# A change to a kernel

A Trainium2 kernel in raw Bass. Each change is traced through the code before it is run; then its result is given, and at the end why.

## The inputs

From the reference program:

~~~python
kernel_name = 'mk_gnn_preln_d2_gnn_r8_6061e9'
~~~

The reference program's inputs, by name, type and shape:

~~~text
x: float32 [6250, 128]
src: int32 [106250]
dst: int32 [106250]
edge_attr_16: float32 [106250, 16]
edge_attr_32: float32 [106250, 32]
L0_gnn_W_src: float32 [128, 128]
L0_gnn_b_src: float32 [128]
L0_gnn_W_dst: float32 [128, 128]
L0_gnn_b_dst: float32 [128]
L0_gnn_W_v: float32 [128, 128]
L0_gnn_b_v: float32 [128]
L1_gnn_W_node: float32 [128, 128]
L1_gnn_fc1: float32 [32, 128]
L1_gnn_b1: float32 [128]
L1_gnn_fc2: float32 [128, 128]
L1_gnn_b2: float32 [128]
L1_gnn_fc3: float32 [128, 128]
L1_gnn_b3: float32 [128]
L1_gnn_W_sh: float32 [16, 128]
L1_gnn_aW1: float32 [160, 128]
L1_gnn_ab1: float32 [128]
L1_gnn_aW2: float32 [128, 128]
L1_gnn_ab2: float32 [128]
L1_gnn_aW3: float32 [128, 8]
L1_gnn_ab3: float32 [8]
L1_gnn_W_out: float32 [128, 128]
~~~

## The kernel

This version passes the check below. Parts that the changes do not touch are left out, as marked.

~~~python
from contextlib import ExitStack
import concourse.bass as bass
from concourse import mybir
F32 = mybir.dt.float32
BF16 = mybir.dt.bfloat16
I32 = mybir.dt.int32
ALU = mybir.AluOpType
ACT = mybir.ActivationFunctionType
AX_X = mybir.AxisListType.X
RMAX = bass.bass_isa.ReduceOp.max
RADD = bass.bass_isa.ReduceOp.add
P = 128
N = 6250
E = 106250
C = 128
NB = -(-N // P)
NBT = NB + 1
NP = NBT * P
IT = 512
TJ = IT // P
NI = (E + NB * (IT - 1)) // IT
# ... lines 22 to 28 stand in the diff
SLOPE = 0.2
# ... lines 30 to 36 stand in the diff
assert NI % U == 0 and NBT % 2 == 0 and (OFF_MAX + IT) <= EP
def item(lap, u, d=0, turn=U):
    v = u + d
    return (lap + v // turn) * turn + v % turn, v % turn, lap + v // turn
def after(i, n):
    return not isinstance(i, int) or i >= n
def ring(s, lap):
    return s % R, lap * (U // R) + s // R
def exists(i, count):
    return not isinstance(i, int) or 0 <= i < count
def hold(eng, passed, *waits):
    for sem, n in waits:
        eng.wait_ge(sem, n)
        eng.sem_inc(passed, 1)
def run_items(eng, step, turns=LAPS, turn=U):
    for lap in (-1, 0):
# ... lines 53 to 57 left out
    for lap in (turns - 1, turns):
        for u in range(turn):
            step(lap, u)
def build(nc, x, src_pad, dst_pad, ea32, ea16, w0cat, b0cat, w1cat, fc1, b1, fc2, b2, fc3, b3, w_sh,
          aw1e, ab1, aw2, ab2, aw3, ab3, w_out, out):
    top = ExitStack()
    with top:
        def sb(name, shape, dt, stack=top):
            return stack.enter_context(nc.sbuf_tensor(name, shape, dt))
        def ps(name, shape, dt=F32, stack=top):
            return stack.enter_context(nc.psum_tensor(name, shape, dt))
        def sem(name, stack=top):
            return stack.enter_context(nc.semaphore(name))
        sp_passed = sem("sp_passed")
        pool_passed = sem("pool_passed")
# ... lines 73 to 80 stand in the diff
        dst_d = [dram(f"dst{l}_d", [NP, 3 * C], BF16) for l in range(2)]
        ea_d = dram("ea_d", [3 * EA, EP], BF16)
        sh_d = dram("sh_d", [3 * SH, EP], BF16)
        msg_d = dram("msg_d", [NI, P, TJ * C], F32)
        ident = sb("ident", [P, P], F32)
        iota_row = sb("iota_row", [P, P], F32)
# ... lines 87 to 92 stand in the diff
        big = sb("big", [P, NBT * 2 * C + NI * TJ * HEADS // 4], F32)
        acc0 = big[:, 0:NBT * 2 * C]
# ... lines 95 to 99 left out
        def norm_vector(eng, chain, source, to_act, from_act, stats, target, relu):
            def link(ins):
                chain[1] += 1
                ins.then_inc(chain[0], 1)
                eng.wait_ge(chain[0], chain[1])
# ... lines 105 to 112 left out
            nc.vector.tensor_scalar(var, var, 1.0 / C, EPS, ALU.mult, ALU.add).then_inc(to_act, 1)
# ... lines 114 to 123 left out
        def index_pass():
            st = ExitStack()
# ... lines 126 to 138 stand in the diff
                first = sb("first", [P, NBT], F32, st)
# ... lines 140 to 145 left out
                s_in = sem("ip_in", st)
                s_const = sem("ip_const", st)
                s_chain = sem("ip_chain", st)
                s_rows = sem("ip_rows", st)
# ... lines 150 to 152 left out
                s_out = sem("ip_out", st)
                s_items = sem("ip_items", st)
                s_back = sem("ip_back", st)
# ... lines 156 to 167 stand in the diff
                            sp.dma_start(base_d[g * P:(g + 1) * P].rearrange("(p k) -> p k", k=1),
                                         base[:, g:g + 1]).then_inc(s_items, 16)
                        sp.wait_ge(s_items, 64)
# ... lines 171 to 177 stand in the diff
                        pool.wait_ge(s_const, 1)
                        nc.gpsimd.affine_select(out=ident[:, :], in_=ident[:, :], compare_op=ALU.not_equal, fill=1.0,
# ... lines 180 to 192 left out
                    def _(dve):
                        chain = [0]
                        def link(ins):
# ... lines 196 to 211 stand in the diff
                            nc.vector.tensor_scalar(junk[:, :], here_f[:, :], float(P * b), 0.0, ALU.is_lt,
                                                    ALU.add, accum_out=count[:, b:b + 1]).then_inc(s_count, 1)
# ... lines 214 to 227 left out
                        for g in range(2):
# ... lines 229 to 236 left out
                            link(nc.vector.scalar_tensor_tensor(out=off, in0=me, scalar=float(IT), in1=off,
                                                                op0=ALU.mult, op1=ALU.add))
                            link(nc.vector.tensor_scalar(table[:, g, 0:1], off, float(OFF_MAX), None, ALU.min))
# ... lines 240 to 245 stand in the diff
            for a, d, k in ((ea32, ea_d, EA), (ea16, sh_d, SH)):
# ... lines 247 to 310 left out
        def node_tables(layer, w_dram, bias_dram):
            st = ExitStack()
            with st:
                pre = f"n{layer}_"
                wcat = sb(pre + "wcat", [P, 3 * C], F32, st)
                bias = sb(pre + "bias", [P, 3 * C], F32, st)
# ... lines 317 to 338 left out
                with nc.Block() as block:
# ... lines 340 to 348 left out
                        def step(lap, u):
                            i, s, _ = item(lap, u, 0, 2)
                            if not exists(i, NBT):
                                return
                            sp.wait_ge(s_row, i + 1)
                            sp.dma_start(rows_d[layer][bass.ds(i * P, P), :], row[:, s, 0:2 * C]).then_inc(s_store[s], 16)
                            sp.wait_ge(s_split, i + 1)
                            sp.dma_start(dst_d[layer][bass.ds(i * P, P), :], split[:, s, :]).then_inc(s_store[s], 16)
# ... lines 357 to 380 left out
                        def step(lap, u):
                            i, s, _ = item(lap, u, 0, 2)
                            if not exists(i, NBT):
                                return
                            if after(i, 2):
                                pool.wait_ge(s_tp, i - 1)
                            nc.gpsimd.tensor_copy(h_b[:, s, :], H[:, bass.ds(i, 1), :].rearrange("p n c -> p (n c)")).then_inc(s_hb, 1)
# ... lines 388 to 401 left out
                    def _(dve):
# ... lines 403 to 429 left out
                        def step(lap, u):
# ... lines 431 to 445 left out
                            nc.vector.tensor_tensor(rest[:, s, :], part, hi, ALU.subtract).then_inc(s_step, 1)
# ... lines 447 to 449 left out
                            nc.vector.tensor_tensor(lo, rest[:, s, :], mid, ALU.subtract).then_inc(s_split, 1)
                        run_items(dve, step, NBT // 2, 2)
        def layer0_edges():
            st = ExitStack()
            with st:
# ... lines 455 to 502 stand in the diff
                    @block.sync
                    def _(sp):
                        def indices(lap, u, d):
                            i, s, lp = item(lap, u, d)
                            if not exists(i, NI):
                                return
                            off = sp.value_load(items_row[0:1, bass.ds(i * 4, 1)], min_val=0, max_val=OFF_MAX)
                            g, gl = ring(s, lp)
                            if after(i, U):
                                hold(sp, sp_passed, (gat[g], 16 * TJ * (gl + 1 - U // R)))
                            sp.dma_start(sidx[s][:, :], src_pad[bass.ds(off, IT)].rearrange("(p j) -> p j", j=TJ)).then_inc(ldi[s], 16)
                        def rows(lap, u, d):
                            i, s, lp = item(lap, u, d)
# ... lines 516 to 518 left out
                            off = sp.value_load(items_row[0:1, bass.ds(i * 4, 1)], min_val=0, max_val=OFF_MAX)
                            row = sp.value_load(items_row[0:1, bass.ds(i * 4 + 1, 1)], min_val=0, max_val=NB * P)
# ... lines 521 to 555 stand in the diff
                                    out=G[:, g, j, :], out_offset=None, in_=rows_d[0][:, :],
# ... lines 557 to 563 stand in the diff
                        def front(lap, u, d):
                            i, s, lp = item(lap, u, d)
                            if not exists(i, NI):
                                return
# ... lines 568 to 574 stand in the diff
                            av = A[b][:, :].rearrange("p (e j) -> p j e", j=TJ)
                            for j in range(TJ):
                                nc.tensor.matmul(av[:, j, :], G[:, g, j, 0:C], ident[:, :], is_transpose=True,
                                                 start=(j == 0), stop=False, skip_group_check=True)
                            for k in range(3):
# ... lines 580 to 773 stand in the diff
                sidx = [sb(f"l1_sidx{k}", [P, TJ], I32, st) for k in range(U)]
                G = sb("l1_G", [P, R, TJ, 2 * C], F32, st)
                lo_t = sb("l1_lo", [P, R, IT], BF16, st)
# ... lines 777 to 779 left out
                oht = sb("l1_oht", [P, R, IT], BF16, st)
# ... lines 781 to 804 left out
                SC = ps("l1_SC", [P, TJ, C], F32, st)
                SP_ = ps("l1_SHP", [P, TJ, C], F32, st)
                LG = ps("l1_LG", [P, TJ, HEADS], F32, st)
# ... lines 808 to 832 left out
                with nc.Block() as block:
                    @block.sync
                    def _(sp):
# ... lines 836 to 853 left out
                        def indices(lap, u, d):
# ... lines 855 to 861 left out
                            sp.dma_start(sidx[s][:, :], src_pad[bass.ds(off, IT)].rearrange("(p j) -> p j", j=TJ)).then_inc(ldi[s], 16)
                        def rows(lap, u, d):
# ... lines 864 to 867 left out
                            off = sp.value_load(items_row[0:1, bass.ds(i * 4, 1)], min_val=0, max_val=OFF_MAX)
                            row = sp.value_load(items_row[0:1, bass.ds(i * 4 + 1, 1)], min_val=0, max_val=NB * P)
                            if after(i, R):
                                hold(sp, sp_passed,
# ... lines 872 to 878 stand in the diff
                                sp.dma_start(t[3 * n:4 * n, g, :], d[0:n, bass.ds(off, IT)]).then_inc(ld[g], 16)
                        def step(lap, u):
                            indices(lap, u, 4)
                            rows(lap, u, 0)
# ... lines 883 to 972 left out
                        def step(lap, u):
                            first(lap, u, 2)
                            second(lap, u, 1)
                            third(lap, u, 0)
# ... lines 977 to 1006 left out
                        def step(lap, u):
                            silu(lap, u, 2, h1p, h1s, h2p, h1_t, H1, 0)
                            silu(lap, u, 2, a1p, a1s, a2p, a1_t, A1, 1)
                            silu(lap, u, 1, h2p, h2s, sc_ready, h2_t, H2, 2)
                            silu(lap, u, 1, a2p, a2s, lg_ready, a2_t, A2, 3)
                            message(lap, u, -1)
                            keep(lap, u, -2)
# ... lines 1014 to 1017 left out
                    def _(dve):
                        done = 0
                        def link(ins):
                            nonlocal done
                            done += 1
                            ins.then_inc(s_cut, 1)
                            dve.wait_ge(s_cut, done)
# ... lines 1025 to 1035 left out
                        def onehot(lap, u, d):
                            i, s, lp = item(lap, u, d)
                            if not exists(i, NI):
                                return
                            g, gl = ring(s, lp)
# ... lines 1041 to 1047 stand in the diff
                            if not exists(i, NI):
                                return
                            b = s % 2
                            g, gl = ring(s, lp)
                            dve.wait_ge(gat[g], 16 * TJ * (gl + 1))
# ... lines 1053 to 1055 left out
                            nc.vector.tensor_tensor(pre_t[:, b, :, :], G[:, g, :, 0:C], SC[:, :, :], ALU.mult).then_inc(t_done, 1)
                            dve.wait_ge(t_done, i + 1)
                            dve.wait_ge(sh_ready, i + 1)
                            nc.vector.tensor_tensor(pre_t[:, b, :, :], pre_t[:, b, :, :], SP_[:, :, :], ALU.add).then_inc(pre_ready, 1)
# ... lines 1060 to 1063 left out
                        def step(lap, u):
                            onehot(lap, u, 3)
                            message(lap, u, 0)
# ... lines 1067 to 1139 left out
                        def link(ins):
                            chain[0] += 1
                            ins.then_inc(s_chain, 1)
                            dve.wait_ge(s_chain, chain[0])
# ... lines 1144 to 1184 left out
                        def step(lap, u):
                            weigh(lap, u, 1)
                            add(lap, u, 0)
# ... lines 1188 to 1237 left out
                        def step(lap, u):
                            i, s, _ = item(lap, u, 0, 2)
                            if not exists(i, NBT):
                                return
                            if after(i, 2):
                                pool.wait_ge(s_tp, i - 1)
                            nc.gpsimd.tensor_copy(a_b[:, s, :], acc1[:, bass.ds(i * C, C)]).then_inc(s_ab, 1)
# ... lines 1245 to 1259 left out
                        def step(lap, u):
                            i, s, _ = item(lap, u, 0, 2)
                            if not exists(i, NBT):
                                return
                            dve.wait_ge(s_pp, i + 1)
                            mine = H[:, bass.ds(i, 1), :].rearrange("p n c -> p (n c)")
                            nc.vector.tensor_tensor(mine, mine, pp[s][:, :], ALU.add).then_inc(s_sum, 1)
# ... lines 1267 to 1285 left out
    def pad(a, shape, at, fill=0):
# ... lines 1287 to 1292 left out
    dst_pad = pad(dst, (EP + 2,), (1,), NO_NODE)
    dst_pad[0] = -1
# ... lines 1295 to 1318 left out
~~~

## The check

Each version is built for the chip and then run in the instruction-level simulator with its race detector on. The run must end, and the outputs must be finite and agree with the reference within bounds. A version can fail by a data race, a semaphore race, a deadlock, NaN or inf, wrong values, a read of memory that it has not written, or a refusal by the build. The simulator fills memory that was never written with NaN and refuses most reads of bytes that still belong to an earlier tile. The race detector takes semaphore waits and drains, with what follows from them, as order. Queue order serves between TensorE's matmuls and transposes, except in the row-tile case below; on another engine it does not order a compute instruction's write after an earlier compute instruction's read, whatever the distance. It also counts as data races, when nothing orders them, two engines on one PSUM bank and 32-partition quadrant, reads included; two matmuls from different row tiles of one tiling mode into one bank and quadrant; and two Pool instructions in which different Q7 cores both read or both write the same 16 partitions, the cores being counted from each operand's start partition. A wait on an engine's compute instruction covers its earlier compute instructions. Most reads of SBUF or PSUM bytes last written under another tensor's name are refused, padding included.

## Change 1, to the kernel above

~~~diff
--- before.py
+++ after.py
@@ -22,7 +22,6 @@
 OFF_MAX = -(-E // IT) * IT
 EQ = -(-(OFF_MAX + IT) // P)
 EP = EQ * P
-SEL_DVE = 3
 HEADS = 8
 EA = 32
 SH = 16
@@ -30,7 +29,7 @@
 EPS = 1e-5
 FAR = -3.0e38
 NO_NODE = 8191
-OFF_RANGE = 16384.0
+CODE = (127 + 7) * P
 U = 8
 R = 4
 LAPS = NI // U
@@ -73,8 +72,7 @@
         def dram(name, shape, dt):
             return nc.dram_tensor(name, shape, dt).ap()
         pen_d = dram("pen_d", [EP], BF16)
-        low_d = dram("low_d", [EP], BF16)
-        pair_d = dram("pair_d", [EP, 2], F32)
+        code_d = dram("code_d", [EP], BF16)
         items_d = dram("items_d", [NI, 4], I32)
         base_d = dram("base_d", [NI], F32)
         rows_d = [dram(f"rows{l}_d", [NP, 2 * C], F32) for l in range(2)]
@@ -87,6 +85,8 @@
         iota_col = sb("iota_col", [P, 2], F32)
         items_row = sb("items_row", [1, NI * 4], I32)
         base_bc = sb("base_bc", [P, NI], F32)
+        mine_bc = sb("mine_bc", [P, NI], F32)
+        ident_b = sb("ident_b", [P, P], BF16)
         local = sb("local", [P, NI * TJ], F32)
         X = sb("X", [P, NBT, C], F32)
         H = sb("H", [P, NBT, C], F32)
@@ -126,13 +126,13 @@
             with st:
                 before = sb("before", [P, EQ], I32, st)
                 here = sb("here", [P, EQ], I32, st)
-                behind = sb("behind", [P, EQ], I32, st)
                 here_f = sb("here_f", [P, EQ], F32, st)
                 flag = sb("flag", [P, EQ], F32, st)
                 pen = sb("pen", [P, EQ], BF16, st)
-                low_i = sb("low_i", [P, EQ], I32, st)
-                low = sb("low", [P, EQ], BF16, st)
-                pair = sb("pair", [P, EQ, 2], F32, st)
+                code_i = sb("code_i", [P, EQ], I32, st)
+                code = sb("code", [P, EQ], BF16, st)
+                mine_f = sb("mine_f", [P, NI], F32, st)
+                mine_i = sb("mine_i", [P, NI], I32, st)
                 junk = sb("junk", [P, EQ], BF16, st)
                 count = sb("count", [P, NBT], F32, st)
                 ones = sb("ones", [P, P], F32, st)
@@ -156,12 +156,11 @@
                 with nc.Block() as block:
                     @block.sync
                     def _(sp):
-                        for k, t in enumerate((before, here, behind)):
+                        for k, t in enumerate((before, here)):
                             sp.dma_start(t[:, :], dst_pad[k:k + EP].rearrange("(p q) -> p q", q=EQ)).then_inc(s_in, 16)
-                        sp.wait_ge(s_rows, 3)
+                        sp.wait_ge(s_rows, 2)
                         sp.dma_start(pen_d.rearrange("(p q) -> p q", q=EQ), pen[:, :]).then_inc(s_out, 16)
-                        sp.dma_start(low_d.rearrange("(p q) -> p q", q=EQ), low[:, :]).then_inc(s_out, 16)
-                        sp.dma_start(pair_d.rearrange("(p q) k -> p q k", q=EQ), pair[:, :, :]).then_inc(s_out, 16)
+                        sp.dma_start(code_d.rearrange("(p q) -> p q", q=EQ), code[:, :]).then_inc(s_out, 16)
                         sp.wait_ge(s_table, 2)
                         for g in range(2):
                             sp.dma_start(items_d[g * P:(g + 1) * P, :], table[:, g, :]).then_inc(s_items, 16)
@@ -171,7 +170,7 @@
                         sp.dma_start(items_row[:, :], items_d.rearrange("(a i) k -> a (i k)", a=1)).then_inc(s_back, 16)
                         sp.dma_start(base_bc[:, :], base_d.partition_broadcast(P)).then_inc(s_back, 16)
                         sp.wait_ge(s_back, 32)
-                        sp.wait_ge(s_out, 48)
+                        sp.wait_ge(s_out, 32)
                     @block.gpsimd
                     def _(pool):
                         nc.gpsimd.memset(ident[:, :], 0.0).then_inc(s_const, 1)
@@ -196,16 +195,13 @@
                             chain[0] += 1
                             ins.then_inc(s_chain, 1)
                             dve.wait_ge(s_chain, chain[0])
-                        dve.wait_ge(s_in, 48)
+                        dve.wait_ge(s_in, 32)
                         link(nc.vector.tensor_tensor(flag[:, :], here[:, :], before[:, :], ALU.not_equal))
                         nc.vector.tensor_scalar(pen[:, :], flag[:, :], FAR, None, ALU.mult).then_inc(s_rows, 1)
-                        link(nc.vector.tensor_scalar(low_i[:, :], here[:, :], P - 1, None, ALU.bitwise_and))
-                        nc.vector.tensor_copy(low[:, :], low_i[:, :]).then_inc(s_rows, 1)
+                        link(nc.vector.tensor_scalar(code_i[:, :], here[:, :], float(CODE), None, ALU.add))
+                        link(nc.vector.tensor_scalar(code_i[:, :], code_i[:, :], 16, None, ALU.logical_shift_left))
+                        nc.vector.tensor_copy(code[:, :], code_i[:, :].bitcast(F32)).then_inc(s_rows, 1)
                         link(nc.vector.tensor_copy(here_f[:, :], here[:, :]))
-                        nc.vector.tensor_copy(pair[:, :, 0], here_f[:, :])
-                        link(nc.vector.tensor_tensor(flag[:, :], here[:, :], behind[:, :], ALU.is_equal))
-                        nc.vector.scalar_tensor_tensor(out=pair[:, :, 1], in0=flag[:, :], scalar=OFF_RANGE,
-                                                       in1=here_f[:, :], op0=ALU.mult, op1=ALU.add).then_inc(s_rows, 1)
                         for b in range(NBT):
                             if b:
                                 dve.wait_ge(s_count, b)
@@ -240,6 +236,13 @@
                             link(nc.vector.tensor_scalar(table[:, g, 1:2], nb, float(P), None, ALU.mult))
                             link(nc.vector.tensor_scalar(table[:, g, 2:3], nb, float(2 * C), None, ALU.mult))
                             nc.vector.tensor_scalar(base[:, g:g + 1], nb, float(P), None, ALU.mult).then_inc(s_table, 1)
+                        nc.vector.tensor_copy(ident_b[:, :], ident[:, :])
+                        dve.wait_ge(s_back, 32)
+                        link(nc.vector.tensor_scalar(mine_f[:, :], base_bc[:, :], iota_col[:, 0:1], float(CODE),
+                                                     ALU.add, ALU.add))
+                        link(nc.vector.tensor_copy(mine_i[:, :], mine_f[:, :]))
+                        link(nc.vector.tensor_scalar(mine_i[:, :], mine_i[:, :], 16, None, ALU.logical_shift_left))
+                        nc.vector.tensor_copy(mine_bc[:, :], mine_i[:, :].bitcast(F32))
         def split_attributes():
             cols = EP // (P // SH) // 8
             chunks = []
@@ -455,48 +458,42 @@
                 sidx = [sb(f"l0_sidx{k}", [P, TJ], I32, st) for k in range(U)]
                 G = sb("l0_G", [P, R, TJ, 2 * C], F32, st)
                 lo_t = sb("l0_lo", [P, R, IT], BF16, st)
-                pen_t = sb("l0_pen", [P, R, IT], BF16, st)
+                pen_t = sb("l0_pen", [P, R, IT + 2], BF16, st)
                 fd_t = sb("l0_fd", [P, R, 3 * C], BF16, st)
-                pair_t = sb("l0_pair", [P, R, TJ, 2], F32, st)
-                ends_t = sb("l0_ends", [P, U, TJ], F32, st)
+                dst_i = sb("l0_dst", [P, NI * TJ], I32, st)
                 oht = sb("l0_oht", [P, R, IT], BF16, st)
-                e_t = sb("l0_e", [P, R, IT + 1], F32, st)
+                e_t = sb("l0_e", [P, 2, IT], F32, st)
                 q_t = sb("l0_q", [P, 2, IT], F32, st)
-                w_t = sb("l0_w", [P, 2, IT], F32, st)
-                c_t = sb("l0_c", [P, 2, IT], F32, st)
-                wv_t = sb("l0_wv", [P, 2, IT], F32, st)
-                s_t = sb("l0_s", [P, 2, IT], F32, st)
-                r_t = sb("l0_r", [P, 2, IT], F32, st)
-                sel = sb("l0_sel", [P, 2, TJ, P], F32, st)
-                sr_e = sb("l0_sre", [P, 2, TJ, 2 * C], F32, st)
+                top_t = sb("l0_top", [P, 2, IT], F32, st)
+                w_t = sb("l0_w", [P, R, IT + 2], F32, st)
+                oh_e = sb("l0_ohe", [P, 2, TJ, P], F32, st)
+                we_t = sb("l0_we", [P, 2, TJ, 2 * C], F32, st)
+                rest_of = sb("l0_rest_of", [P, R], F32, st)
                 A = [ps(f"l0_A{k}", [P, IT], F32, st) for k in range(2)]
-                V = [ps(f"l0_V{k}", [P, IT], F32, st) for k in range(2)]
-                sr_p = [ps(f"l0_srp{k}", [P, 2, 2 * C], F32, st) for k in range(2)]
-                accp = ps("l0_accp", [P, 2 * C], F32, st)
+                W = [ps(f"l0_W{k}", [P, TJ, C], F32, st) for k in range(2)]
+                OH = ps("l0_OH", [P, TJ, P], F32, st)
+                accp = [ps(f"l0_accp{k}", [P, IT], F32, st) for k in range(2)]
                 ldi = [sem(f"l0_ldi{k}", st) for k in range(U)]
                 ld = [sem(f"l0_ld{k}", st) for k in range(R)]
                 gat = [sem(f"l0_gat{k}", st) for k in range(R)]
+                dst_here = sem("l0_dst_here", st)
                 oht_ready = sem("l0_oht_ready", st)
-                pairs_done = sem("l0_pairs_done", st)
                 a_ready = sem("l0_a_ready", st)
-                v_ready = sem("l0_v_ready", st)
                 a_copied = sem("l0_a_copied", st)
                 e_ready = sem("l0_e_ready", st)
-                carry_ready = sem("l0_carry_ready", st)
                 q_ready = sem("l0_q_ready", st)
+                top_ready = sem("l0_top_ready", st)
+                drop_ready = sem("l0_drop_ready", st)
                 gap_ready = sem("l0_gap_ready", st)
-                up_ready = sem("l0_up_ready", st)
-                down_ready = sem("l0_down_ready", st)
                 w_ready = sem("l0_w_ready", st)
-                c_ready = sem("l0_c_ready", st)
+                wt_ready = sem("l0_wt_ready", st)
+                oh_ready = sem("l0_oh_ready", st)
+                ohe_ready = sem("l0_ohe_ready", st)
+                rest_ready = sem("l0_rest_ready", st)
+                we_ready = sem("l0_we_ready", st)
                 wv_ready = sem("l0_wv_ready", st)
-                s_ready = sem("l0_s_ready", st)
-                r_ready = sem("l0_r_ready", st)
-                srt_ready = sem("l0_srt_ready", st)
-                sre_ready = sem("l0_sre_ready", st)
-                sel_pool = sem("l0_sel_pool", st)
-                sel_dve = sem("l0_sel_dve", st)
                 accp_ready = sem("l0_accp_ready", st)
+                acc_scaled = sem("l0_acc_scaled", st)
                 acc_done = sem("l0_acc_done", st)
                 zeroed = sem("l0_zeroed", st)
                 with nc.Block() as block:
@@ -521,35 +518,25 @@
                             if after(i, R):
                                 hold(sp, sp_passed,
                                      (a_ready, i - R + 1),
-                                     (gap_ready, i - R + 1),
-                                     (pairs_done, 2 * (i - R + 1)))
-                            sp.dma_start(lo_t[:, g, :], low_d[bass.ds(off, IT)].partition_broadcast(P)).then_inc(ld[g], 16)
-                            sp.dma_start(pen_t[:, g, :], pen_d[bass.ds(off, IT)].partition_broadcast(P)).then_inc(ld[g], 16)
+                                     (top_ready, i - R + 1))
+                            sp.dma_start(lo_t[:, g, :], code_d[bass.ds(off, IT)].partition_broadcast(P)).then_inc(ld[g], 16)
+                            sp.dma_start(pen_t[:, g, 0:IT], pen_d[bass.ds(off, IT)].partition_broadcast(P)).then_inc(ld[g], 16)
                             sp.dma_start(fd_t[:, g, :], dst_d[0][bass.ds(row, P), :]).then_inc(ld[g], 16)
-                            sp.dma_start(pair_t[:, g, :, :], pair_d[bass.ds(off, IT), :].rearrange("(p j) k -> p j k", j=TJ)).then_inc(ld[g], 16)
+                            sp.dma_start(dst_i[:, bass.ds(i * TJ, TJ)],
+                                         dst_pad[bass.ds(off + 1, IT)].rearrange("(p j) -> p j", j=TJ)).then_inc(dst_here, 16)
                         def step(lap, u):
                             indices(lap, u, 4)
                             rows(lap, u, 0)
                         run_items(sp, step)
                     @block.gpsimd
                     def _(pool):
-                        def select(lap, u, d):
-                            i, s, _ = item(lap, u, d)
-                            if not exists(i, NI):
-                                return
-                            hold(pool, pool_passed, (pairs_done, 2 * (i + 1)))
-                            if after(i, 2):
-                                hold(pool, pool_passed, (accp_ready, i - 1))
-                            for j in range(SEL_DVE, TJ):
-                                nc.gpsimd.tensor_scalar(sel[:, s % 2, j, :], iota_row[:, :], ends_t[:, s, j:j + 1], None,
-                                                        ALU.is_equal).then_inc(sel_pool, 1)
                         def gather(lap, u, d):
                             i, s, lp = item(lap, u, d)
                             if not exists(i, NI):
                                 return
                             g, _ = ring(s, lp)
                             if after(i, R):
-                                hold(pool, pool_passed, (v_ready, i - R + 1))
+                                hold(pool, pool_passed, (wv_ready, i - R + 1))
                             hold(pool, pool_passed, (ldi[s], 16 * (lp + 1)))
                             for j in range(TJ):
                                 nc.gpsimd.indirect_dma_start(
@@ -557,7 +544,6 @@
                                     in_offset=bass.IndirectOffsetOnAxis(ap=sidx[s][:, j:j + 1], axis=0)).then_inc(gat[g], 16)
                         def step(lap, u):
                             gather(lap, u, 4)
-                            select(lap, u, -1)
                         run_items(pool, step)
                     @block.tensor
                     def _(pe):
@@ -568,7 +554,7 @@
                             b = s % 2
                             g, gl = ring(s, lp)
                             pe.wait_ge(gat[g], 16 * TJ * (gl + 1))
-                            pe.wait_ge(ld[g], 64 * (gl + 1))
+                            pe.wait_ge(ld[g], 48 * (gl + 1))
                             pe.wait_ge(oht_ready, i + 1)
                             if after(i, 2):
                                 pe.wait_ge(a_copied, i - 1)
@@ -580,194 +566,203 @@
                                 last = nc.tensor.matmul(A[b][:, :], fd_t[:, g, k * C:(k + 1) * C], oht[:, g, :],
                                                         start=False, stop=(k == 2), skip_group_check=True)
                             last.then_inc(a_ready, 1)
-                        def values(lap, u, d):
-                            i, s, lp = item(lap, u, d)
-                            if not exists(i, NI):
-                                return
-                            g, gl = ring(s, lp)
-                            vv = V[s % 2][:, :].rearrange("p (e j) -> p j e", j=TJ)
-                            pe.wait_ge(gat[g], 16 * TJ * (gl + 1))
-                            if after(i, 2):
-                                pe.wait_ge(wv_ready, i - 1)
+                        def turn(lap, u, d):
+                            i, s, lp = item(lap, u, d)
+                            if not exists(i, NI):
+                                return
+                            b = s % 2
+                            g, _ = ring(s, lp)
+                            ov = oht[:, g, :].rearrange("p (e j) -> p j e", j=TJ)
+                            wv = w_t[:, g, 0:IT].rearrange("p (e j) -> p j e", j=TJ)
+                            if after(i, 1):
+                                pe.wait_ge(ohe_ready, i)
                             for j in range(TJ):
-                                last = nc.tensor.matmul(vv[:, j, :], G[:, g, j, C:2 * C], ident[:, :], is_transpose=True,
+                                last = nc.tensor.matmul(OH[:, j, :], ov[:, j, :], ident_b[:, :],
                                                         start=(j == 0), stop=(j == TJ - 1), skip_group_check=True)
-                            last.then_inc(v_ready, 1)
-                        def turn(lap, u, d):
-                            i, s, _ = item(lap, u, d)
-                            if not exists(i, NI):
-                                return
-                            b = s % 2
-                            pe.wait_ge(s_ready, i + 1)
-                            pe.wait_ge(r_ready, i + 1)
-                            if after(i, 1):
-                                pe.wait_ge(sre_ready, 2 * i)
+                            last.then_inc(oh_ready, 1)
+                            pe.wait_ge(w_ready, i + 1)
+                            if after(i, 2):
+                                pe.wait_ge(we_ready, i - 1)
                             for j in range(TJ):
-                                for k, t in enumerate((s_t, r_t)):
-                                    tv = t[:, b, :].rearrange("p (e j) -> p j e", j=TJ)
-                                    last = nc.tensor.matmul(sr_p[j // 2][:, j % 2, k * C:(k + 1) * C], tv[:, j, :],
-                                                            ident[:, :], is_transpose=True,
-                                                            start=(j % 2 == 0 and k == 0), stop=(j % 2 == 1 and k == 1),
-                                                            skip_group_check=True)
-                                if j % 2:
-                                    last.then_inc(srt_ready, 1)
+                                last = nc.tensor.matmul(W[b][:, j, :], wv[:, j, :], ident[:, :], is_transpose=True,
+                                                        start=(j == 0), stop=(j == TJ - 1), skip_group_check=True)
+                            last.then_inc(wt_ready, 1)
                         def collect(lap, u, d):
-                            i, s, _ = item(lap, u, d)
-                            if not exists(i, NI):
-                                return
-                            b = s % 2
-                            pe.wait_ge(sel_dve, i + 1)
-                            pe.wait_ge(sel_pool, (TJ - SEL_DVE) * (i + 1))
-                            pe.wait_ge(sre_ready, 2 * (i + 1))
-                            if after(i, 1):
-                                pe.wait_ge(acc_done, i)
+                            i, s, lp = item(lap, u, d)
+                            if not exists(i, NI):
+                                return
+                            b = s % 2
+                            g, _ = ring(s, lp)
+                            pe.wait_ge(ohe_ready, i + 1)
+                            pe.wait_ge(we_ready, i + 1)
+                            pe.wait_ge(wv_ready, i + 1)
+                            if after(i, 2):
+                                pe.wait_ge(acc_done, i - 1)
+                            nc.tensor.matmul(accp[b][:, 2 * C:3 * C], w_t[:, g, IT:IT + 1].to_broadcast([P, P]), ident[:, :],
+                                             is_transpose=True, start=True, stop=True, skip_group_check=True)
                             for j in range(TJ):
-                                last = nc.tensor.matmul(accp[:, :], sel[:, b, j, :], sr_e[:, b, j, :],
-                                                        start=(j == 0), stop=(j == TJ - 1))
+                                last = nc.tensor.matmul(accp[b][:, 0:2 * C], oh_e[:, b, j, :], we_t[:, b, j, :],
+                                                        start=(j == 0), stop=(j == TJ - 1), skip_group_check=True)
                             last.then_inc(accp_ready, 1)
                         def step(lap, u):
+                            turn(lap, u, 0)
+                            collect(lap, u, -1)
                             front(lap, u, 2)
-                            turn(lap, u, -1)
-                            collect(lap, u, -2)
-                            values(lap, u, 1)
                         run_items(pe, step)
                     @block.scalar
                     def _(act):
-                        act.wait_ge(zeroed, 5)
                         def bring(lap, u, d):
                             i, s, _ = item(lap, u, d)
                             if not exists(i, NI):
                                 return
                             act.wait_ge(a_ready, i + 1)
+                            if after(i, 2):
+                                act.wait_ge(gap_ready, i - 1)
+                            nc.scalar.activation(e_t[:, s % 2, :], A[s % 2][:, :], ACT.Copy).then_inc(a_copied, 1)
+                        def exps(lap, u, d):
+                            i, s, lp = item(lap, u, d)
+                            if not exists(i, NI):
+                                return
+                            g, _ = ring(s, lp)
+                            act.wait_ge(drop_ready, i + 1)
+                            act.wait_ge(gap_ready, i + 1)
+                            nc.scalar.activation(w_t[:, g, 0:IT + 1], w_t[:, g, 0:IT + 1], ACT.Exp).then_inc(w_ready, 1)
+                        def onehots(lap, u, d):
+                            i, s, lp = item(lap, u, d)
+                            if not exists(i, NI):
+                                return
+                            b = s % 2
+                            g, _ = ring(s, lp)
+                            act.wait_ge(oh_ready, i + 1)
+                            if after(i, 2):
+                                act.wait_ge(accp_ready, i - 1)
+                            nc.scalar.activation(oh_e[:, b, :, :], OH[:, :, :], ACT.Copy).then_inc(ohe_ready, 1)
                             if after(i, R):
-                                act.wait_ge(gap_ready, i - R + 2)
-                            nc.scalar.activation(e_t[:, s % R, 1:IT + 1], A[s % 2][:, :], ACT.Copy).then_inc(a_copied, 1)
-                        def exps(lap, u, d):
+                                act.wait_ge(acc_scaled, i - R + 1)
+                            nc.scalar.activation(rest_of[:, g:g + 1], oht[:, g, 0:1], ACT.Copy, scale=-1.0,
+                                                 bias=1.0).then_inc(rest_ready, 1)
+                        def weights(lap, u, d):
                             i, s, _ = item(lap, u, d)
                             if not exists(i, NI):
                                 return
                             b = s % 2
-                            act.wait_ge(gap_ready, i + 1)
-                            if after(i, 2):
-                                act.wait_ge(r_ready, i - 1)
-                                act.wait_ge(s_ready, i - 1)
-                            nc.scalar.activation(c_t[:, b, :], w_t[:, b, :], ACT.Relu).then_inc(up_ready, 1)
-                            act.wait_ge(up_ready, i + 1)
-                            nc.scalar.activation(w_t[:, b, :], w_t[:, b, :], ACT.Relu, scale=-1.0).then_inc(down_ready, 1)
-                            nc.scalar.activation(c_t[:, b, :], c_t[:, b, :], ACT.Exp, scale=-1.0).then_inc(c_ready, 1)
-                            act.wait_ge(down_ready, i + 1)
-                            nc.scalar.activation(w_t[:, b, :], w_t[:, b, :], ACT.Exp, scale=-1.0).then_inc(w_ready, 1)
-                        def evacuate(lap, u, d):
-                            i, s, _ = item(lap, u, d)
-                            if not exists(i, NI):
-                                return
-                            b = s % 2
+                            act.wait_ge(wt_ready, i + 1)
                             if after(i, 2):
                                 act.wait_ge(accp_ready, i - 1)
-                            for k in range(2):
-                                act.wait_ge(srt_ready, 2 * i + k + 1)
-                                nc.scalar.activation(sr_e[:, b, 2 * k:2 * k + 2, :], sr_p[k][:, :, :],
-                                                     ACT.Copy).then_inc(sre_ready, 1)
-                        def step(lap, u):
+                            nc.scalar.activation(we_t[:, b, :, 0:C], W[b][:, :, :], ACT.Copy).then_inc(we_ready, 1)
+                        def step(lap, u):
+                            exps(lap, u, 0)
+                            onehots(lap, u, 0)
+                            weights(lap, u, 0)
                             bring(lap, u, 2)
-                            evacuate(lap, u, -1)
-                            exps(lap, u, 1)
                         run_items(act, step)
                     @block.vector
                     def _(dve):
-                        for t in (acc0, e_t[:, :, :], q_t[:, :, :], s_t[:, :, :], r_t[:, :, :]):
+                        for t in (acc0, q_t[:, :, :], pen_t[:, :, IT:IT + 2]):
                             nc.vector.memset(t, 0.0).then_inc(zeroed, 1)
-                        dve.wait_ge(zeroed, 5)
+                        dve.wait_ge(zeroed, 3)
                         def onehot(lap, u, d):
                             i, s, lp = item(lap, u, d)
                             if not exists(i, NI):
                                 return
                             g, gl = ring(s, lp)
-                            dve.wait_ge(ld[g], 64 * (gl + 1))
+                            dve.wait_ge(ld[g], 48 * (gl + 1))
                             if after(i, R):
                                 dve.wait_ge(a_ready, i - R + 1)
-                            if after(i, U):
-                                dve.wait_ge(sel_pool, (TJ - SEL_DVE) * (i - U + 1))
-                                dve.wait_ge(sel_dve, i - U + 1)
-                            nc.vector.tensor_scalar(oht[:, g, :], lo_t[:, g, :], iota_col[:, 0:1], None,
+                                dve.wait_ge(oh_ready, i - R + 1)
+                                dve.wait_ge(rest_ready, i - R + 1)
+                            nc.vector.tensor_scalar(oht[:, g, :], lo_t[:, g, :], mine_bc[:, bass.ds(i, 1)], None,
                                                     ALU.is_equal).then_inc(oht_ready, 1)
-                            mine = base_bc[:, bass.ds(i, 1)].to_broadcast([P, TJ])
-                            nc.vector.tensor_tensor(local[:, bass.ds(i * TJ, TJ)], pair_t[:, g, :, 0], mine,
-                                                    ALU.subtract).then_inc(pairs_done, 1)
-                            nc.vector.tensor_tensor(ends_t[:, s, :], pair_t[:, g, :, 1], mine,
-                                                    ALU.subtract).then_inc(pairs_done, 1)
-                        def maximum(lap, u, d):
-                            i, s, lp = item(lap, u, d)
-                            if not exists(i, NI):
-                                return
-                            b = s % 2
-                            g, gl = ring(s, lp)
-                            e = e_t[:, g, 1:IT + 1]
+                        def leaky(lap, u, d):
+                            i, s, _ = item(lap, u, d)
+                            if not exists(i, NI):
+                                return
+                            e = e_t[:, s % 2, :]
                             dve.wait_ge(a_copied, i + 1)
                             nc.vector.scalar_tensor_tensor(out=e, in0=e, scalar=SLOPE, in1=e,
                                                            op0=ALU.mult, op1=ALU.max).then_inc(e_ready, 1)
-                            if after(i, 1):
-                                dve.wait_ge(gap_ready, i)
-                            nc.vector.tensor_copy(e_t[:, g, 0:1], e_t[:, (g - 1) % R, IT:IT + 1]).then_inc(carry_ready, 1)
-                            dve.wait_ge(ld[g], 64 * (gl + 1))
+                        def running(lap, u, d):
+                            i, s, lp = item(lap, u, d)
+                            if not exists(i, NI):
+                                return
+                            b = s % 2
+                            g, gl = ring(s, lp)
+                            dve.wait_ge(ld[g], 48 * (gl + 1))
                             dve.wait_ge(e_ready, i + 1)
-                            dve.wait_ge(carry_ready, i + 1)
-                            nc.vector.tensor_tensor_scan(q_t[:, b, :], e_t[:, g, 0:IT], pen_t[:, g, :],
-                                                         q_t[:, 1 - b, IT - 1:IT], ALU.max, ALU.add).then_inc(q_ready, 1)
+                            nc.vector.tensor_tensor_scan(q_t[:, b, :], pen_t[:, g, 0:IT], e_t[:, b, :],
+                                                         q_t[:, 1 - b, IT - 1:IT], ALU.add, ALU.max).then_inc(q_ready, 1)
+                        def back(lap, u, d):
+                            i, s, lp = item(lap, u, d)
+                            if not exists(i, NI):
+                                return
+                            b = s % 2
+                            g, _ = ring(s, lp)
                             dve.wait_ge(q_ready, i + 1)
-                            if after(i, 2):
-                                dve.wait_ge(s_ready, i - 1)
-                                dve.wait_ge(wv_ready, i - 1)
-                            nc.vector.tensor_tensor(w_t[:, b, :], e, q_t[:, b, :], ALU.subtract).then_inc(gap_ready, 1)
-                        def sums(lap, u, d):
-                            i, s, _ = item(lap, u, d)
-                            if not exists(i, NI):
-                                return
-                            b = s % 2
-                            dve.wait_ge(w_ready, i + 1)
-                            dve.wait_ge(v_ready, i + 1)
-                            if after(i, 2):
-                                dve.wait_ge(r_ready, i - 1)
-                            nc.vector.tensor_tensor(wv_t[:, b, :], w_t[:, b, :], V[b][:, :], ALU.mult).then_inc(wv_ready, 1)
-                            dve.wait_ge(c_ready, i + 1)
-                            if after(i, 2):
-                                dve.wait_ge(srt_ready, 2 * (i - 1))
-                            if after(i, 1):
-                                dve.wait_ge(s_ready, i)
-                                dve.wait_ge(r_ready, i)
-                            nc.vector.tensor_tensor_scan(s_t[:, b, :], c_t[:, b, :], w_t[:, b, :],
-                                                         s_t[:, 1 - b, IT - 1:IT], ALU.mult, ALU.add).then_inc(s_ready, 1)
-                            dve.wait_ge(wv_ready, i + 1)
-                            nc.vector.tensor_tensor_scan(r_t[:, b, :], c_t[:, b, :], wv_t[:, b, :],
-                                                         r_t[:, 1 - b, IT - 1:IT], ALU.mult, ALU.add).then_inc(r_ready, 1)
-                        def select(lap, u, d):
-                            i, s, _ = item(lap, u, d)
-                            if not exists(i, NI):
-                                return
-                            dve.wait_ge(pairs_done, 2 * (i + 1))
+                            nc.vector.tensor_tensor_scan(top_t[:, b, ::-1], pen_t[:, g, IT:0:-1], q_t[:, b, ::-1],
+                                                         FAR, ALU.add, ALU.max).then_inc(top_ready, 1)
+                        def gap(lap, u, d):
+                            i, s, lp = item(lap, u, d)
+                            if not exists(i, NI):
+                                return
+                            b = s % 2
+                            g, _ = ring(s, lp)
+                            dve.wait_ge(top_ready, i + 1)
+                            if after(i, R):
+                                dve.wait_ge(accp_ready, i - R + 1)
+                            nc.vector.tensor_scalar(w_t[:, g, IT:IT + 1], q_t[:, 1 - b, IT - 1:IT], top_t[:, b, 0:1], 0.0,
+                                                    ALU.subtract, ALU.min).then_inc(drop_ready, 1)
+                            nc.vector.tensor_tensor(w_t[:, g, 0:IT], e_t[:, b, :], top_t[:, b, :],
+                                                    ALU.subtract).then_inc(gap_ready, 1)
+                        def weigh(lap, u, d):
+                            i, s, lp = item(lap, u, d)
+                            if not exists(i, NI):
+                                return
+                            b = s % 2
+                            g, gl = ring(s, lp)
+                            dve.wait_ge(gat[g], 16 * TJ * (gl + 1))
+                            dve.wait_ge(we_ready, i + 1)
                             if after(i, 2):
                                 dve.wait_ge(accp_ready, i - 1)
-                            nc.vector.tensor_tensor(sel[:, s % 2, 0:SEL_DVE, :],
-                                                    iota_row[:, :].unsqueeze(1).to_broadcast([P, SEL_DVE, P]),
-                                                    ends_t[:, s, 0:SEL_DVE].unsqueeze(2).to_broadcast([P, SEL_DVE, P]),
-                                                    ALU.is_equal).then_inc(sel_dve, 1)
-                        def add(lap, u, d):
-                            i, s, _ = item(lap, u, d)
-                            if not exists(i, NI):
-                                return
+                            nc.vector.tensor_tensor(we_t[:, b, :, C:2 * C], we_t[:, b, :, 0:C], G[:, g, :, C:2 * C],
+                                                    ALU.mult).then_inc(wv_ready, 1)
+                        def scale(lap, u, d):
+                            i, s, lp = item(lap, u, d)
+                            if not exists(i, NI):
+                                return None
+                            b = s % 2
+                            g, _ = ring(s, lp)
                             at = dve.value_load(items_row[0:1, bass.ds(i * 4 + 2, 1)], min_val=0, max_val=NB * 2 * C)
+                            mine = acc0[:, bass.ds(at, 2 * C)]
+                            dve.wait_ge(rest_ready, i + 1)
                             dve.wait_ge(accp_ready, i + 1)
                             if after(i, 1):
                                 dve.wait_ge(acc_done, i)
-                            mine = acc0[:, bass.ds(at, 2 * C)]
-                            nc.vector.tensor_tensor(mine, mine, accp[:, :], ALU.add).then_inc(acc_done, 1)
-                        def step(lap, u):
+                            both = mine.rearrange("p (k c) -> p k c", k=2)
+                            nc.vector.scalar_tensor_tensor(out=both,
+                                                           in0=accp[b][:, 2 * C:3 * C].unsqueeze(1).to_broadcast([P, 2, C]),
+                                                           scalar=rest_of[:, g:g + 1], in1=both,
+                                                           op0=ALU.max, op1=ALU.mult).then_inc(acc_scaled, 1)
+                            return mine
+                        def add(lap, u, d, mine):
+                            i, s, _ = item(lap, u, d)
+                            if not exists(i, NI):
+                                return
+                            dve.wait_ge(acc_scaled, i + 1)
+                            nc.vector.tensor_tensor(mine, mine, accp[s % 2][:, 0:2 * C], ALU.add).then_inc(acc_done, 1)
+                        def step(lap, u):
+                            leaky(lap, u, 1)
+                            mine = scale(lap, u, -2)
+                            running(lap, u, 1)
+                            add(lap, u, -2, mine)
+                            back(lap, u, 1)
+                            weigh(lap, u, 0)
+                            gap(lap, u, 1)
                             onehot(lap, u, 3)
-                            maximum(lap, u, 1)
-                            sums(lap, u, 0)
-                            select(lap, u, -1)
-                            add(lap, u, -3)
                         run_items(dve, step)
+                        dve.wait_ge(dst_here, 16 * NI)
+                        nc.vector.tensor_tensor(local[:, :].rearrange("p (i j) -> p i j", j=TJ),
+                                                dst_i[:, :].rearrange("p (i j) -> p i j", j=TJ),
+                                                base_bc[:, :].unsqueeze(2).to_broadcast([P, NI, TJ]), ALU.subtract)
         def layer1_edges():
             st = ExitStack()
             with st:
@@ -872,7 +867,7 @@
                                      (a1p, i - R + 1),
                                      (h1p, i - R + 1),
                                      (sh_ready, i - R + 1))
-                            sp.dma_start(lo_t[:, g, :], low_d[bass.ds(off, IT)].partition_broadcast(P)).then_inc(ld[g], 16)
+                            sp.dma_start(lo_t[:, g, :], code_d[bass.ds(off, IT)].partition_broadcast(P)).then_inc(ld[g], 16)
                             sp.dma_start(pd_t[:, g, :], dst_d[1][bass.ds(row, P), :]).then_inc(ld[g], 16)
                             for t, d, n in ((ea_t, ea_d, EA), (sh_t, sh_d, SH)):
                                 sp.dma_start(t[0:3 * n, g, :], d[:, bass.ds(off, IT)]).then_inc(ld[g], 16)
@@ -1041,7 +1036,7 @@
                             dve.wait_ge(ld[g], 96 * (gl + 1))
                             if after(i, R):
                                 dve.wait_ge(a1p, i - R + 1)
-                            nc.vector.tensor_scalar(oht[:, g, :], lo_t[:, g, :], iota_col[:, 0:1], None,
+                            nc.vector.tensor_scalar(oht[:, g, :], lo_t[:, g, :], mine_bc[:, bass.ds(i, 1)], None,
                                                     ALU.is_equal).then_inc(oht_ready, 1)
                         def message(lap, u, d):
                             i, s, lp = item(lap, u, d)
~~~

### Trace

1. The diff, hunk by hunk.
 - Constants: `SEL_DVE` and `OFF_RANGE` go; `CODE` = 134*128 = 17152.
 - DRAM: `low_d` and `pair_d` go; `code_d` comes.
 - SBUF: `mine_bc` (1 KiB) and `ident_b` (256 B) are new and persistent.
 - Index pass: `behind`, `low_i`, `low`, `pair` go; `code_i`, `code`, `mine_f`, `mine_i` come. Counts `s_in` 48→32, `s_rows` 3→2, `s_out` 48→32. A DVE tail builds `ident_b` and `mine_bc`.
 - Layer 0: new tiles, PSUM `A`x2, `W`x2, `OH`, `accp`x2, and new semaphores. SP rows load `dst_i`; `ld` counts 64→48. Pool's `select` goes. PE has `turn`, `collect`, `front`; ACT `exps`, `onehots`, `weights`, `bring`; DVE is rewritten, with `local` formed at the end.
 - Layer 1: `code_d` feeds `lo_t`, and `mine_bc[:, bass.ds(i, 1)]` is the scalar of its one-hot.

2. Index counts. Two loads give `s_in` 32. `pen` and `code` each add to `s_rows`, giving 2; two stores give `s_out` 32. `code_i` goes through two linked steps, then the copy. The DVE tail waits `s_back` 32, which SP raises after `s_table` 2; DVE raised that earlier, so no cycle arises. The counts agree.

3. Is the code exact and finite? `here` lies in 0..8191, so the sum is 17152..25343, 0x4300..0x62FF. Shifted left by 16 these are finite fp32 values with zero low halves, hence exact in BF16. `mine_f` is base + partition + CODE, shifted alike. Both integers are far below 2^24, and the Trainium skill says the Vector engine's integer arithmetic through fp32 is exact below that. Equality means the same full node id, so edges of another block match nothing.

4. Is `ident` complete when DVE copies it? Pool's `affine_select` follows `pool.wait_ge(s_const, 1)`. DVE's own wait on `s_const` lies in omitted lines; the tail also needs `iota_col`, which the printed item formula probably used as `me`. The printed lines show no failure. The last copies carry no increment, but the old final `acc_done` also had no later waiter in its block, so the block end is what orders readers.

5. Space. `e_t` falls from 8208 to 4096 bytes, four 4096-byte tiles go, `w_t` grows by 4128, and `top_t` and `dst_i` add 4096 each; layer 0 shrinks. PSUM holds 2+2+1+2 = 7 banks of 8, and each `accp` use fits in one 2 KiB bank.

6. `dst_i`. NI = 131289 // 512 = 256 items, four columns each, never reused. Highest read: OFF_MAX + 1 + 512 = 107009, within EP + 2 = 107010. `dst_here` reaches 4096 and DVE waits for just that total, `16 * NI`. The values equal those of the old `here`.

7. Scans. `running`: state = max(state + pen, e). Item 0 starts from the zeroed `q_t[:, 1, 511]`, and its first pen is FAR because `dst_pad[0] = -1`. `back` pairs `top[511-k]` with `pen[512-k]`; column 512 was zeroed by the memset of `pen_t[:, :, IT:IT + 2]`, and DMAs write only 0:IT. So `top` is the segment maximum and all gaps are ≤ 0. FAR plus a normal value remains finite.

8. Scale logic. `w_t[:, g, 512]` is exp(min(q_prev - top[0], 0)). The broadcast transpose puts channel c's value in column c of every row of `accp[b][:, 256:384]`. `rest_of` is 0 for edge 0's node, else 1; max with a factor ≤ 1 scales only that node. If that node is new, its accumulator is 0. For a node spanning items, the earlier base is q[511], the q_prev used. The arithmetic yields the same sum of weights and weighted sum.

9. PSUM bits. In `collect`, the transpose with `start=True` fills 256:384; the matmul with `start=(j == 0)` then clears bits over the bank. The Trainium skill's PSUM page says bits are cleared, not data, so the factors survive, and j=1..3 accumulate in 0:256. `OH` and `W` start once per bank and write disjoint columns.

10. Slot reuse, item 4 as middle trip.
 - `e_t[0]`: `bring(4)` waits gap_ready 3, item 2's last reader.
 - `w_t[0]`: `gap(4)` waits accp_ready 1, covering PE's reads of item 0 and through them the ACT write.
 - `oht[0]`: `onehot(4)` waits a_ready, oh_ready and rest_ready at 1, covering all three readers.
 - `G`: `gather(4)` waits wv_ready 1; this follows we, wt, w, gap, q, e, a_copied and thus PE's `front(0)`.
 - `pen_t`: waits top_ready 1, the later of two DVE readers. `lo_t` and `fd_t`: a_ready 1 follows `oht_ready`.

11. Does `running(i)` overwrite `q_t[b]` while `gap(i-1)` reads its last column? Queue order would not serve. But `leaky(i)` follows `gap(i-1)` on DVE, and `running(i)` waits `e_ready, i + 1`, raised by `leaky(i)`; a wait on it covers the earlier gap. `top_t` is covered likewise by `q_ready`.

12. PSUM and outputs. `turn(i)` waits ohe_ready i for the single `OH` and we_ready i-1 for `W[b]`. `collect(i)` waits acc_done i-1, so both `scale(i-2)` and `add(i-2)` have left that bank. `oh_e[b]` and both halves of `we_t[b]` wait accp_ready i-1. `rest_of[g]` waits acc_scaled i-3. `scale(i)` waits acc_done i, so `acc0` is serial.

13. Deadlock. At step n, PE `turn(n)` issues OH before needing w_ready n+1. ACT `exps(n)` needs `gap(n)`, from DVE step n-1; that needs `bring(n)`, from ACT step n-2, and `front(n)`, from PE step n-2. DVE step n-1 also needs `collect(n-3)` from PE step n-2 and `weights(n-1)` from ACT step n-1. `collect(n-1)` needs `weigh(n-1)`, which precedes `gap(n)`. `front(n+2)` needs `onehot(n+2)` from DVE step n-1. Every dependence points backwards. Step 0 has items 0 and 1 fronted in lap -1; at the end, d=-2 finishes item 255 in the extra lap.

14. Semaphores. Each compute counter has one producer. `ld[g]` advances for item i+4 only after a_ready and top_ready of i, past its waiters; `gat` only after `weigh(i)`. The `zeroed` wait dropped from ACT guarded the old zeroed `e_t`, now written wholly before reading.

15. Operands. `scale` and `add` each take one PSUM input; OH is a BF16 matmul into fp32; transposes keep F32. The dynamic pointer scalar `mine_bc[:, bass.ds(i, 1)]` and reversed scan slices are the least ordinary forms; no printed line refuses them.

16. Forecast. No fault was found. The riskiest new access is `running` over `q_t` after `gap`, closed by `dve.wait_ge(e_ready, i + 1)`. Leftover doubt is builder acceptance of the dynamic scalar and negative steps. The version should pass.

Verdict before the run: it passes the check (chance of passing: 77 in 100).

### Result

The version passed the check. It also gave the right result on a Trainium2 chip.

## Why change 1 passed

A near version failed with a data race:

~~~text
PsumBankConflict: PSUM bank conflict (core 0): Activation READ(l0_W0) and the earlier DVE READ(l0_W0) both use PSUM bank 2, partitions 0-31, and nothing orders them: the earlier instruction is DVE instruction #414 and engine Activation is only synchronized with DVE instructions through #409.
Prior Instruction I-4007 : DVE TensorTensor wait:S[l0_wt_ready]>=1 out=[dt.float32@l0_we_set+128:[[2048, 128], [256, 4], [1, 128]]] in=[dt.float32@l0_W0_set:[[512, 128], [1, 512]], dt.float32@l0_G_set+128:[[4096, 128], [256, 4], [1, 128]]] op=AluOpType.mult  update:S[l0_wv_ready]++1
[cut]
~~~

From that version to this one:

~~~diff
--- before.py
+++ after.py
@@ -584,5 +584,4 @@
                             if after(i, 2):
                                 pe.wait_ge(we_ready, i - 1)
-                                pe.wait_ge(wv_ready, i - 1)
                             for j in range(TJ):
                                 last = nc.tensor.matmul(W[b][:, j, :], wv[:, j, :], ident[:, :], is_transpose=True,
@@ -722,8 +721,8 @@
                             g, gl = ring(s, lp)
                             dve.wait_ge(gat[g], 16 * TJ * (gl + 1))
-                            dve.wait_ge(wt_ready, i + 1)
+                            dve.wait_ge(we_ready, i + 1)
                             if after(i, 2):
                                 dve.wait_ge(accp_ready, i - 1)
-                            nc.vector.tensor_tensor(we_t[:, b, :, C:2 * C], W[b][:, :, :], G[:, g, :, C:2 * C],
+                            nc.vector.tensor_tensor(we_t[:, b, :, C:2 * C], we_t[:, b, :, 0:C], G[:, g, :, C:2 * C],
                                                     ALU.mult).then_inc(wv_ready, 1)
                         def scale(lap, u, d):
~~~

The place that could most easily have broken is the shared use of the `W[b]` bank. PE `turn` writes it. ACT `weights` then reads it after `act.wait_ge(wt_ready, i + 1)` and copies it to the first half of `we_t`. DVE `weigh` needs the same values. Here it waits `dve.wait_ge(we_ready, i + 1)` and multiplies `we_t[:, b, :, 0:C]`, so ACT is the only reader of `W`. The next PE write of that bank waits `pe.wait_ge(we_ready, i - 1)`, which suffices.

The near version had DVE read `W[b][:, :, :]` itself after `wt_ready`, the same count that releases ACT. The two reads then had no order. The message names this pair for item 0: DVE instruction #414 (`I-4007`, `wait:S[l0_wt_ready]>=1`) and an Activation read of `l0_W0`, with ACT synchronized with DVE only through #409. Its extra `pe.wait_ge(wv_ready, i - 1)` kept PE from overwriting a bank DVE still read, but did not order ACT's and DVE's reads of the same item.

The rule that two engines' reads of one bank and quadrant conflict comes from the message. The Trainium skill's PSUM page agrees: ScalarE and VectorE reads on one bank and quadrant raised `PSUM_COLLISION`. The near version on a chip: not run.

The trace in hindsight. The forecast was right. Step 12 came nearest to deciding it: it orders PE's writes of `W[b]` against `we_ready`. It does not ask whether a second engine also reads `W`; the fact that `weigh` reads `we_t` instead is left unsaid.

Step 6 is false in "Highest read: OFF_MAX + 1 + 512 = 107009": that is the exclusive end; the last index read is 107008, inside the 107010 entries. The conclusion stands.

Step 4 rested on left-out lines (the `s_const` wait, the use of `iota_col`) and on the block end as order. The simulator pass and the right chip result settle the builder doubt of step 15 about the dynamic scalar and reversed slices; the simulator pass settles step 4's ordering only for its race detector.

To carry over. When a change lets a second engine use a matmul result, check whether both engines read the PSUM bank after the same wait.
